# A change to a kernel

A Trainium2 kernel in raw Bass. Each change is traced through the code before it is run; then its result is given, and at the end why.

## The inputs

From the reference program:

~~~python
kernel_name = 'mk_perceiver_d1_seqx_r4_20a85d'
~~~

The reference program's inputs, by name, type and shape:

~~~text
x: float32 [8, 64, 256]
ctx_768: float32 [8, 1601, 192]
mask_BxS2_bk0: bool [8, 1601]
L0_xattn_ln_x_g: float32 [192]
L0_xattn_ln_x_b: float32 [192]
L0_xattn_ln_l_g: float32 [256]
L0_xattn_ln_l_b: float32 [256]
L0_xattn_qn_g: float32 [64]
L0_xattn_kn_g: float32 [64]
L0_xattn_Wq: float32 [256, 256]
L0_xattn_Wkv: float32 [512, 192]
L0_xattn_Wlkv: float32 [512, 256]
L0_xattn_Wo: float32 [256, 256]
L0_xattn_bo: float32 [256]
L0_attn_mu0: float32 [256]
L0_attn_W_x0: float32 [160, 256]
L0_attn_W_x2: float32 [256, 160]
L0_attn_x_bias: float32 [5, 256]
L0_attn_W_r: float32 [128, 256]
L0_attn_W_w1: float32 [64, 256]
L0_attn_W_w2: float32 [128, 64]
L0_attn_b_w2: float32 [128]
L0_attn_W_k: float32 [128, 256]
L0_attn_W_v: float32 [256, 256]
L0_attn_W_g: float32 [256, 256]
L0_attn_bonus: float32 [4, 32]
L0_attn_gn_weight: float32 [256]
L0_attn_gn_bias: float32 [256]
L0_attn_W_o: float32 [256, 256]
L0_ffn_gate_w: float32 [16, 256]
L0_ffn_e_bias: float32 [16]
L0_ffn_gate_proj: float32 [16, 128, 256]
L0_ffn_up_proj: float32 [16, 128, 256]
L0_ffn_down_proj: float32 [16, 256, 128]
L0_ffn_shared_gate_w: float32 [128, 256]
L0_ffn_shared_up_w: float32 [128, 256]
L0_ffn_shared_down_w: float32 [256, 128]
~~~

## The kernel

This version passes the check below. Parts that the changes do not touch are left out, as marked.

~~~python
from contextlib import ExitStack
import numpy as np
import concourse.bass as bass
from concourse import mybir
F32 = mybir.dt.float32
F32R = mybir.dt.float32r
BF16 = mybir.dt.bfloat16
U8 = mybir.dt.uint8
I32 = mybir.dt.int32
ALU = mybir.AluOpType
ACT = mybir.ActivationFunctionType
AX = mybir.AxisListType
P = 128
B, T, D = 8, 64, 256
S, DC = 1601, 192
H, DH = 4, 64
NT = B * T // P
# ... lines 18 to 22 left out
ROW = DC + 1
# ... lines 24 to 27 left out
NG = (FULL + 1) // 2 + 1
NPAIR = H // 2
NE, INTER, TOPK, TOPG, NGRP = 16, 128, 4, 2, 4
LEVELS = 6
TAKEN, NEVER = -2.0 ** 127, 2.0 ** 127
LN_EPS = 1e-5
# ... lines 34 to 55 left out
def build(nc, a, out):
    x_dram = a["x"].rearrange("b t d -> (b t) d").rearrange("(i p) d -> p i d", p=P)
    out_dram = out.rearrange("b t d -> (b t) d").rearrange("(i p) d -> p i d", p=P)
    with ExitStack() as ctx:
        def sb(name, shape, dt=F32):
            return ctx.enter_context(nc.sbuf_tensor(name, shape, dt))
        def sem(name):
            return ctx.enter_context(nc.semaphore(name))
        bank = ctx.enter_context(nc.psum_tensor("bank", [P, 8, 512], F32))
        ps = [bank[:, i, :] for i in range(8)]
        y_bank, misc = ps[6], ps[7]
        arena = sb("arena", [P, ARENA])
        def carve(at, *shapes, of=arena):
            views = []
            for shape in shapes:
                n = int(np.prod(shape[1:]))
                v = of[0:shape[0], at:at + n]
                if len(shape) == 3:
                    v = v.rearrange("p (a b) -> p a b", a=shape[1])
                if len(shape) == 4:
                    v = v.rearrange("p (a b c) -> p a b c", a=shape[1], b=shape[2])
                views.append(v)
                at += n
            assert at <= ARENA, at
            return (*views, at)
# ... lines 81 to 88 left out
        gu_part = [[split_a[:, 2 * i + part] for part in range(2)] for i in range(2)]
        down_part = [[split_a[:, 4 + i, part] for part in range(2)] for i in range(2)]
        x_part = [split_b[:, 2 * part:2 * part + 2] for part in range(2)]
        inter_part = [split_b[:, 4 + part] for part in range(2)]
        best = sb("best", [P, NT, 8])
        gbefore = sb("gbefore", [P, 16])
# ... lines 95 to 100 stand in the diff
        cols = sb("cols", [P, 23])
        lnl_g, lnl_b, mu0, bonus, qg, kg = (cols[:, i:j] for i, j in ((0, 2), (2, 4), (4, 6), (6, 7), (7, 8), (8, 9)))
        xbias = cols[:, 9:19].rearrange("p (c i) -> p c i", c=2)
        gnw, gnb = cols[:, 19:21], cols[:, 21:23]
        qkg = sb("qkg", [P, 1])
        wo = sb("wo", [P, 2, D])
# ... lines 107 to 121 left out
        X = sb("X", [P, NT, D])
        big = sb("big", [P, NT, D])
        st = sb("st", [P, NT, 6])
        mv = sb("mv", [P, NT, 2])
        rs = sb("rs", [P, NT])
# ... lines 127 to 131 left out
        *ctxT, at = carve(0, *[(P, 2, MROW)] * 2)
        xh0, xh1, at = carve(at, *[(P, FULL + 1, ROW)] * 2)
        *ksq, at = carve(at, *[(P, 2, D)] * 2)
        at_temp = 13056
        assert at <= at_temp
        xh2, xh3, at = carve(at_temp, *[(P, FULL + 1, ROW)] * 2)
# ... lines 138 to 144 stand in the diff
        cmv = sb("cmv", [P, 2, FULL + 1, 2])
        cve = sb("cve", [P, 2, FULL + 1])
        crs = sb("crs", [P, 2, FULL + 1])
        csd = sb("csd", [P, FULL + 1])
        sdT = sb("sdT", [FULL + 1, P])
        side_low = sb("side_low", [SMALL, 2, 256], F32R)
# ... lines 151 to 158 left out
        ysb, olat, yT, diag, mbc, row_max_part, _ = carve(0, (P, NPAIR, ROW), (P, NPAIR, P), (P, 2, NPAIR, P), (P, NPAIR, P), (P, D), (P, D), of=side)
        wt, xpb, fe, _ = carve(0, (65, B * T), (32, B * T), (P, 12, NT, NE), of=side)
        experts, at = carve(0, (P, NE + 1, 3 * 2 * INTER))
        ed = experts[:, :, 4 * INTER:]
        delta, at = carve(at, (P, 2, B * T))
        at_mixed = at
        *mixed, at_tmix = carve(at, *[(P, 2, B * T)] * 5)
        aT, _ = carve(at_mixed, (P, NT, H, P))
        sil0, sil1, inter0, inter1, at_pw = carve(at_mixed, *[(P, B * T)] * 4)
        sil, inter = [sil0, sil1], [inter0, inter1]
        *tmix, at = carve(at_tmix, *[(P, B * T)] * 2)
        on, _ = carve(at_tmix - 2 * 2 * B * T, (P, NT, D))
        rblk1, _ = carve(at_tmix, (P, H, NT, P // 2))
        xpa, rT, rkT, ew, vn, sgT, ex, ruk, rblk0, at = carve(
            at, (P, B * T), (P, B * T), (P, B * T), (P, NT, 128), (P, NT, D), (P, 2, B * T), (P, LEVELS, B * T), (P, B * T), (P, H, NT, P // 2))
        rhead = [wkv[:], big[:].rearrange("p i d -> p (i d)").rearrange("p (h k) -> p h k", h=2)]
        rblk = [rblk0, rblk1]
        acc = ex[:, 0:2, :].rearrange("p a (i d) -> p (a i) d", d=D)
        vd = delta.rearrange("p c k -> p (c k)").rearrange("p (i d) -> p i d", d=D)
        wv_mean = sb("wv_mean", [P, 2, 2 * H])
        dcoef = sb("dcoef", [P, NT, 4])
        hs = sb("hs", [P, 4, NT * H])
        fg = sb("fg", [P, 8, NT, NGRP])
        gw = sb("gw", [P, 3, NT, 16])
# ... lines 183 to 189 stand in the diff
        wkT_mm = sem("wkT_mm"); wkT_evac = sem("wkT_evac")
        lat_mm = sem("lat_mm"); vlat_mm = sem("vlat_mm"); vlat_evac = sem("vlat_evac")
        lat_sq = sem("lat_sq"); lat_ss = sem("lat_ss"); lat_r = sem("lat_r"); lat_n = sem("lat_n")
        lat_nT = sem("lat_nT"); lat_nT_evac = sem("lat_nT_evac"); lat_kT_evac = sem("lat_kT_evac")
        fold_mm = sem("fold_mm"); fold_high = sem("fold_high"); fold_low = sem("fold_low")
        refold_mm = sem("refold_mm"); refold_high = sem("refold_high"); refold_low = sem("refold_low"); key_twin = sem("key_twin")
        cstat = sem("cstat"); caggr = sem("caggr"); ctx_ready = sem("ctx_ready")
        sdT_mm = sem("sdT_mm"); sdT_evac = sem("sdT_evac")
        sd_rest = sem("sd_rest"); xs_split = sem("xs_split"); xs_rest = sem("xs_rest"); xs_early = sem("xs_early"); xs_small = sem("xs_small"); xs_side = sem("xs_side"); side_in = [sem(f"side_in{i}") for i in range(3)]
        k_mm = sem("k_mm"); k_sq = sem("k_sq"); k_ss = sem("k_ss"); k_r = sem("k_r"); s_norm = sem("s_norm"); s_max = sem("s_max")
        ls_mm = sem("ls_mm"); ls_evac = sem("ls_evac")
        max_ready = sem("max_ready"); maxT_mm = sem("maxT_mm"); max_diag = sem("max_diag"); mbc_mm = sem("mbc_mm"); mbc_evac = sem("mbc_evac")
        shifted = sem("shifted"); exp_done = sem("exp_done")
        y_part = sem("y_part"); y_mm = sem("y_mm"); y_evac = sem("y_evac"); olat_mm = sem("olat_mm"); olat_evac = sem("olat_evac")
        yT_mm = sem("yT_mm"); yT_evac = sem("yT_evac"); o_mm = sem("o_mm"); o_evac = sem("o_evac")
        res_mm = sem("res_mm"); res_add = sem("res_add")
        d_ready = sem("d_ready"); xx_ready = sem("xx_ready"); xp_mm = sem("xp_mm"); xp_act = sem("xp_act")
        wx2_zero = sem("wx2_zero"); wx2_in = sem("wx2_in"); mu_mm = sem("mu_mm"); mu_use = sem("mu_use"); mixed_even = sem("mixed_even"); mixed_odd = sem("mixed_odd")
        r_mm = sem("r_mm"); r_evac = sem("r_evac"); kk_mm = sem("kk_mm"); kk_evac = sem("kk_evac")
        w1_mm = sem("w1_mm"); w1_act = sem("w1_act"); w2_mm = sem("w2_mm"); w2_act = sem("w2_act")
        v_mm = sem("v_mm"); v_evac = sem("v_evac"); g_mm = sem("g_mm"); g_act = sem("g_act")
        e_mm = sem("e_mm"); e_act = sem("e_act"); ruk_ready = sem("ruk_ready"); dc_mm = sem("dc_mm")
        wv_centred = sem("wv_centred"); r_block = sem("r_block"); dc_evac = sem("dc_evac"); vd_ready = sem("vd_ready"); a_zero = sem("a_zero"); left_ready = sem("left_ready"); right_ready = sem("right_ready"); a_mm = sem("a_mm"); a_pick = sem("a_pick")
        av_mm = sem("av_mm"); o_sq = sem("o_sq")
        gn_var = sem("gn_var"); gn_r = sem("gn_r"); o_gated = sem("o_gated"); oT2_mm = sem("oT2_mm"); oT2_evac = sem("oT2_evac"); oT2_ready = sem("oT2_ready")
        gu_high = sem("gu_high"); gu_low = sem("gu_low"); ed_high = sem("ed_high"); ed_low = sem("ed_low")
        x_high = sem("x_high"); x_low = sem("x_low"); inter_high = sem("inter_high"); inter_low = sem("inter_low")
        gate_mm = sem("gate_mm"); gate_exp = sem("gate_exp"); comb_ready = sem("comb_ready")
        gu_mm = sem("gu_mm"); silu = sem("silu"); inter_ready = sem("inter_ready"); down_mm = sem("down_mm"); acc_done = sem("acc_done")
        pool_tick = sem("pool_tick"); vec_tick = sem("vec_tick")
# ... lines 220 to 240 left out
            return sn[(b // 2) % 2][lat_rows(b), FULL + 1, :]
        def key_banks(n):
            return (2, 4, 0)[n % 3]
        FOLD_BANK = (4, 5, 2, 3)
        def spare_bank(b):
# ... lines 246 to 252 stand in the diff
            return sn[1][:, 2 * i:2 * i + 2, :].rearrange("p a d -> p (a d)")
        @block.sync
        def _(sp):
            def load_context(b, part):
                full = a["ctx_768"][b, 0:FULL * P, :].rearrange("(p t) d -> p t d", t=FULL)
# ... lines 258 to 261 left out
            def load_turned(b, c):
# ... lines 263 to 268 left out
                if c == 1:
                    if b == 0:
                        sp.wait_ge(mask_ready, 1)
# ... lines 272 to 284 left out
            sp.dma_start(X[:], x_dram).then_inc(x_in, 16)
            for c in range(2):
                sp.dma_start(wkv_raw[0:CH[c], c, :], a["t_Wkv"][c * P:c * P + CH[c], :]).then_inc(setup_in, 16)
# ... lines 288 to 290 left out
            sp.dma_start(wq[:], a["t_Wq"].rearrange("(c p) n -> p c n", p=P)).then_inc(lat_in, 16)
            sp.dma_start(wlkv[:], a["t_Wlkv"].rearrange("(c p) n -> p c n", p=P)).then_inc(lat_in, 16)
            sp.wait_ge(pool_const, 1)
# ... lines 294 to 350 left out
            for i in range(NT):
                sp.wait_ge(acc_done, NE * NT + i + 1)
                sp.dma_start(out_dram[:, i, :], acc[:, i, :]).then_inc(stored, 16)
# ... lines 354 to 357 left out
        EXPERT = 3 * 16
        @block.gpsimd
        def _(pool):
            tick = [0]
            def then(ins):
                tick[0] += 1
# ... lines 364 to 370 stand in the diff
            for i in (0, 1):
                then(pool.memset(xh[i][:, :, DC:DC + 1], 1.0))
            pool.memset(qb[:], 0.0).then_inc(pool_const, 1)
            pool.wait_ge(pool_const, 1)
            def rstd(n):
                lo, hi = NORMS[n]
                pool.wait_ge(ln_aggr, n + 1)
                then(pool.tensor_scalar(rs[:, lo:hi], mv[:, lo:hi, 1], LN_EPS, None, ALU.add))
                pool.tensor_tensor(rs[:, lo:hi], rs[:, lo:hi], neg_half[:, 0:hi - lo], ALU.pow).then_inc(ln_rstd, 1)
            def context_scales(b):
                pool.wait_ge(caggr, 2 * b + 2)
                k = b % 2
                then(pool.tensor_scalar(cve[:, k], cmv[:, k, :, 1], LN_EPS, None, ALU.add))
                then(pool.tensor_tensor(crs[:, k], cve[:, k], neg_half[:, 0:FULL + 1], ALU.pow))
                if b:
                    pool.wait_ge(sdT_mm, b)
                pool.tensor_tensor(csd[:], cve[:, k], crs[:, k], ALU.mult).then_inc(ctx_ready, 2)
            def mask_bias():
                pool.wait_ge(mask_in_sem, 16)
                pool.tensor_scalar(mask_flat[:], mask_in[:], 1.0, -MASKED, ALU.subtract, ALU.mult).then_inc(mask_ready, 1)
            def latent_rms(half):
                pool.wait_ge(lat_ss, 4 * (half + 1))
                of_half = lambda v: v[:].rearrange("p (j x) -> p j x", j=2)[:, :, 2 * H * half:2 * H * (half + 1)]
                then(pool.tensor_scalar(of_half(qkr), of_half(qkss), 1.0 / DH, 1e-16, ALU.mult, ALU.max))
                pool.tensor_tensor(of_half(qkr), of_half(qkr), neg_half[:, 0:4 * H].rearrange("p (j x) -> p j x", j=2), ALU.pow).then_inc(lat_r, 1)
# ... lines 396 to 404 left out
                    pool.wait_ge(side_in[(n - 2) % 3], 32 * ((n - 2) // 3 + 1))
                pool.tensor_tensor(side_low[:, n % 2, 0:k], raw[0:SMALL, 1], v[0:SMALL, 2, 0:k].bitcast(F32), ALU.subtract).then_inc(xs_side, 1)
            def sd_low(b):
                pool.wait_ge(sdT_evac, b + 1)
                pool.tensor_tensor(sd_part[:, 1, :], sdT[:], sd_part[:, 0, :].bitcast(F32), ALU.subtract).then_inc(sd_rest, 1)
            def key_scales(n):
# ... lines 411 to 419 stand in the diff
            latent_rms(1)
            sd_low(0)
            split_rest(0)
            split_rest(1)
            for u in range(groups):
                b, g = divmod(u, NG)
# ... lines 426 to 431 left out
                key_scales(u)
                if u == 0:
                    pool.wait_ge(fold_mm, 4)
                    pool.wait_ge(vlat_mm, 2)
                    pool.wait_ge(lat_nT, 4)
                    for i in (2, 3):
# ... lines 438 to 447 stand in the diff
                pool.tensor_tensor(mixed[i][:, 1, :], tmix[1][:], xT[:, 1, :], ALU.add).then_inc(mixed_odd, 1)
                pool.wait_ge(mixed_odd, k + 1)
                if k == 3:
                    pool.wait_ge(r_mm, 1)
                    pool.wait_ge(w1_mm, 1)
# ... lines 453 to 456 left out
            pool.tensor_tensor(vd.rearrange("p i (h d) -> p (i h) d", h=H), vn.rearrange("p i (h d) -> p (i h) d", h=H),
                               dcoef[:].rearrange("p i h -> p (i h)").unsqueeze(2).broadcast_to([P, NT * H, DH]), ALU.mult).then_inc(vd_ready, 1)
            def gate_up_low(e):
                pool.wait_ge(gu_high, e + 1)
                pool.tensor_tensor(gu_part[e % 2][1].rearrange("p a b -> p (a b)"), experts[:, e, 0:512], gu_part[e % 2][0].rearrange("p a b -> p (a b)").bitcast(F32), ALU.subtract).then_inc(gu_low, 1)
            def down_low(e):
                pool.wait_ge(ed_high, e + 1)
                pool.tensor_tensor(down_part[e % 2][1], ed[:, e, :], down_part[e % 2][0].bitcast(F32), ALU.subtract).then_inc(ed_low, 1)
            for h in range(2):
                pool.wait_ge(gn_var, h + 1)
                part = slice(2 * H * h, 2 * H * (h + 1))
# ... lines 468 to 476 stand in the diff
                    gate_up_low(e + 2)
                if e + 1 < NE + 1:
                    down_low(e + 1)
        @block.tensor
        def _(pe):
            def mm(out_, l, r, start=True, stop=True, shared=False):
                return nc.tensor.matmul(out_, l, r, start=start, stop=stop, skip_group_check=shared)
            def keep_warm(to, n):
                for _ in range(n):
                    mm(to[:, 0:2 * P], ident[:], wo[:, 0, :])
            LATENT_BANK = (2, 3, 6, 7)
            def weight_sums():
                pe.wait_ge(pool_const, 1)
                pe.wait_ge(wkv_scaled, 1)
                for c in range(2):
                    mm(ps[4][:], ones[0:CH[c], :], wkv[0:CH[c], c, :], c == 0, c == 1)
                for c in range(2):
# ... lines 494 to 500 stand in the diff
                last.then_inc(tok_T, 1)
            def latent_queries(i):
                pe.wait_ge(tok_T_evac, 2)
                pe.wait_ge(lat_in, LATENT)
                to = ps[LATENT_BANK[i]]
                for c in range(2):
                    mm(to[:, 0:D], xT[:, c, i * P:(i + 1) * P], wq[:, c, :], c == 0, c == 1)
                for c in range(2):
                    last = mm(to[:, D:2 * D], xT[:, c, i * P:(i + 1) * P], wlkv[:, c, 0:D], c == 0, c == 1)
                last.then_inc(lat_mm, 1)
            def latent_values(k):
                for i in (2 * k, 2 * k + 1):
                    for c in range(2):
                        last = mm(ps[k][:, (i % 2) * D:(i % 2 + 1) * D], xT[:, c, i * P:(i + 1) * P], wlkv[:, c, D:2 * D], c == 0, c == 1)
                last.then_inc(vlat_mm, 1)
            def turn_queries():
                pe.wait_ge(lat_n, 2)
                for j in range(2):
                    for pair in range(NPAIR):
                        for i in range(NT):
                            last = nc.tensor.transpose(ps[LATENT_BANK[2 * j + pair]][:, i * P:(i + 1) * P], qk[:, j, i, pair * P:(pair + 1) * P], ident[:])
# ... lines 522 to 529 left out
            def turn_sd(b):
# ... lines 531 to 535 left out
                to = misc if b else ps[5]
# ... lines 537 to 544 left out
            def refold_queries(b):
# ... lines 546 to 549 left out
                for c in range(2):
                    for pair in range(NPAIR):
                        last = mm(misc[0:TWIN[c], (2 * c + pair) * P:(2 * c + pair + 1) * P], wkT[:, pair, c * P:c * P + TWIN[c]], qb[:, b * NPAIR + pair, :])
# ... lines 553 to 584 left out
            def turn_max(b):
# ... lines 586 to 594 left out
                for pair in range(NPAIR):
                    last = nc.tensor.transpose(misc[:, pair * P:(pair + 1) * P], row_max_part[:, pair * P:(pair + 1) * P], ident[:])
                last.then_inc(maxT_mm, 1)
            def spread_max(b):
                pe.wait_ge(max_diag, b + 1)
                mm(misc[:, 0:D], ones[:], diag[:].rearrange("p j k -> p (j k)")).then_inc(mbc_mm, 1)
            def context_sum(m):
# ... lines 602 to 611 left out
                if g == NG - 1:
                    for pair in range(NPAIR):
                        last = mm(y_bank[:, pair * D + ROW:pair * D + ROW + 1], lat_tile(b)[:, pair * P:(pair + 1) * P], ones[lat_rows(b), 0:1],
                                  False, pair == NPAIR - 1, shared=True)
                    last.then_inc(y_mm, 1)
            def latent_out(b):
# ... lines 618 to 623 left out
                for pair in range(NPAIR):
                    last = mm(misc[:, pair * P:(pair + 1) * P], lat_tile(b)[:, pair * P:(pair + 1) * P], vlat[lat_rows(b), b // 2, pair * P:(pair + 1) * P])
                last.then_inc(olat_mm, 1)
            def turn_sum(b):
# ... lines 628 to 631 left out
                for c in range(2):
                    for pair in range(NPAIR):
                        last = nc.tensor.transpose(misc[0:HEIGHT[c], (2 * c + pair) * P:(2 * c + pair + 1) * P], ysb[:, pair, c * P:c * P + HEIGHT[c]], ident[:])
                last.then_inc(yT_mm, 1)
            def head_out(b):
                pe.wait_ge(yT_evac, 2 * (b + 1))
                for pair in range(NPAIR):
                    to = misc[:, pair * P:(pair + 1) * P]
# ... lines 640 to 644 left out
            def project(i, to):
                pe.wait_ge(o_evac, 4 * (i + 1) if i else 8)
                if i == 0:
                    pe.wait_ge(mixer_in, MIXER)
                for c in range(NPAIR):
                    mm(to, oT[:, c, i * P:(i + 1) * P], wo[:, c, :], c == 0, False)
                last = mm(to, ones_row, bo[:], False, True)
# ... lines 652 to 658 stand in the diff
                last.then_inc(tok_T, 1)
            def first_rates(half):
                part = slice(half * 2 * P, (half + 1) * 2 * P)
                pe.wait_ge(xx_ready, 2 * (half + 1))
                for c in range(2):
                    mm(ps[2 * half][:, 0:2 * P], wx0[:, c, 0:P], mixed[0][:, c, part], c == 0, c == 1)
# ... lines 665 to 670 stand in the diff
                latent_queries(i)
            turn_key_weights()
            latent_values(0)
            latent_values(1)
            turn_sd(0)
            turn_queries()
            fold_queries()
            for u in range(steps):
# ... lines 679 to 685 left out
                if g == 0 and b == 6:
                    project(0, misc[:, 0:D])
                    project(1, misc[:, D:2 * D])
# ... lines 689 to 704 left out
                if g == 4 and b == 7:
                    pe.wait_ge(olat_evac, 6)
                    turn_tokens(0, misc)
# ... lines 708 to 890 left out
        def _(act):
# ... lines 892 to 900 left out
            def evac_values(k):
                act.wait_ge(vlat_mm, k + 1)
                A(vlat[:, 2 * k:2 * k + 2, :].rearrange("p i d -> p (i d)"), ps[k][:], ACT.Copy).then_inc(vlat_evac, 1)
            def evac_queries():
                act.wait_ge(qkg_ready, 1)
                for pair in range(NPAIR):
                    act.wait_ge(lat_nT, pair + 1)
                    for h in range(2):
                        part = slice(h * DH, (h + 1) * DH)
                        last = A(qb[part, pair::NPAIR, h * T:(h + 1) * T], ps[2 + pair][part, :].rearrange("p (b t) -> p b t", b=B), ACT.Copy,
                                 scale=qkg[part, 0:1])
                last.then_inc(lat_nT_evac, 1)
            def fold_high_part(j):
                pair, c = divmod(j, 2)
                act.wait_ge(fold_mm, j + 1)
                A(keyq[0:TWIN[c], 2 * c, 1:5, pair * P:(pair + 1) * P], ps[FOLD_BANK[j]][0:TWIN[c], :].rearrange("p (b q) -> p b q", b=4), ACT.Copy).then_inc(fold_high, 1)
            def refold_high_part(b):
                act.wait_ge(refold_mm, b - 3)
                for c in range(2):
                    last = A(keyq[0:TWIN[c], 2 * c, b % 4 + 1, :], misc[0:TWIN[c], 2 * c * P:2 * (c + 1) * P], ACT.Copy)
                last.then_inc(refold_high, 1)
            def twin(lo, hi):
                for j in range(2):
                    last = A(keyq[96:P, 2 + j, lo:hi, :], keyq[32 * j:32 * j + 32, 2, lo:hi, :].bitcast(F32), ACT.Copy)
                last.then_inc(key_twin, 1)
            def evac_sd(b):
# ... lines 927 to 929 left out
                A(sd_part[:, 0, :], (misc if b else ps[5])[0:FULL + 1, 0:P], ACT.Copy)
                A(sdT[:], (misc if b else ps[5])[0:FULL + 1, 0:P], ACT.Copy).then_inc(sdT_evac, 1)
            def split_high(n):
# ... lines 933 to 940 left out
                A(xs[n % 3][:, 0, 0:k], ctxT[b % 2][:, 0, 256 * g:256 * g + k], ACT.Copy).then_inc(xs_split, 1)
            def split_small(n):
# ... lines 943 to 946 left out
                A(xs[n % 3][0:96, 2:4, 0:k], ctxT[b % 2][0:96, 1:2, 256 * g:256 * g + k].broadcast_to([96, 2, k]), ACT.Copy).then_inc(xs_small, 1)
            def scale_context(n):
# ... lines 949 to 953 left out
                for t in tiles(g):
                    A(xh[b % 4][0:rows(t), t, 0:DC], xh[b % 4][0:rows(t), t, 0:DC], ACT.Copy, scale=crs[0:rows(t), b % 2, t:t + 1])
# ... lines 956 to 970 left out
            def evac_max(b):
# ... lines 972 to 974 left out
                A(mbc[:], misc[:, 0:D], ACT.Copy).then_inc(mbc_evac, 1)
            def evac_latent_scores(b):
# ... lines 977 to 980 left out
                A(lat_tile(b), spare_bank(b)[lat_rows(b), 0:D], ACT.Copy, scale=DH ** -0.5).then_inc(ls_evac, 1)
            def evac_turned_sum(b):
                act.wait_ge(yT_mm, b + 1)
                for c in range(2):
                    A(yT[0:HEIGHT[c], c, :, :], misc[0:HEIGHT[c], 2 * c * P:2 * (c + 1) * P].rearrange("p (j q) -> p j q", j=NPAIR), ACT.Copy).then_inc(yT_evac, 1)
            def evac_heads(b):
                act.wait_ge(o_mm, b + 1)
                for h in range(2):
                    part = slice(h * DH, (h + 1) * DH)
                    A(oT[part, :, b * T:(b + 1) * T], misc[part, 0:2 * P].rearrange("p (j k) -> p j k", j=NPAIR)[:, :, h * T:(h + 1) * T], ACT.Copy).then_inc(o_evac, 1)
            def evac_tokens(k, bank):
                act.wait_ge(tok_T, 2 + k)
                A(xT[:, :, (k % 2) * 2 * P:(k % 2 + 1) * 2 * P], bank[:].rearrange("p (c k) -> p c k", c=2), ACT.Copy).then_inc(tok_T_evac, 1)
            def first_tanh(half):
                part = slice(half * 2 * P, (half + 1) * 2 * P)
# ... lines 996 to 1001 stand in the diff
            act.wait_ge(wkT_mm, 1)
            A(wkT[:], ps[4][:, 0:388].rearrange("p (j k) -> p j k", j=NPAIR), ACT.Copy).then_inc(wkT_evac, 1)
            evac_values(0)
            evac_values(1)
            evac_sd(0)
# ... lines 1007 to 1014 left out
            for u in range(steps):
                b, g = divmod(u, NG)
                if g == 5 and b == 7:
                    evac_tokens(0, misc)
# ... lines 1019 to 1054 left out
            A(rT[:], ps[4][:], ACT.Copy).then_inc(r_evac, 1)
            for h in range(H):
                last = A(rhead[h // 2][:, h % 2, :], ps[4][:], ACT.Copy, scale=headsel[:, h:h + 1])
# ... lines 1058 to 1061 left out
            A(rkT[:], ps[6][:], ACT.Copy).then_inc(kk_evac, 1)
# ... lines 1063 to 1068 left out
            for j in range(2):
                act.wait_ge(v_mm, j + 1)
                A(vn[:, 2 * j:2 * j + 2, :], ps[j][:], ACT.Copy).then_inc(v_evac, 1)
                if j == 0:
                    act.wait_ge(dc_mm, 1)
                    A(dcoef[:].rearrange("p i h -> p (i h)"), ps[3][:, 0:NT * H], ACT.Copy).then_inc(dc_evac, 1)
# ... lines 1075 to 1077 left out
            def gate_up_high(e):
                if e >= 2:
                    act.wait_ge(gu_mm, 2 * (e - 1))
                A(gu_part[e % 2][0].rearrange("p a b -> p (a b)"), experts[:, e, 0:512], ACT.Copy).then_inc(gu_high, 1)
            def down_high(e):
                if e >= 2:
                    act.wait_ge(down_mm, 2 * (e - 1))
                A(down_part[e % 2][0], ed[:, e, :], ACT.Copy).then_inc(ed_high, 1)
# ... lines 1086 to 1089 left out
            for half in range(2):
                tl = slice(2 * half, 2 * half + 2)
                act.wait_ge(av_mm, half + 1)
                A(big[:, tl, :], ps[4 + half][:].rearrange("p (i d) -> p i d", i=2), ACT.Square).then_inc(o_sq, 1)
# ... lines 1094 to 1098 left out
            for half in range(2):
                evac_tokens(2 + half, ps[4 + half])
                part = slice(half * 2 * P, (half + 1) * 2 * P)
                A(x_part[0][:, :, part], ps[4 + half][:].rearrange("p (c k) -> p c k", c=2), ACT.Copy).then_inc(x_high, 1)
            act.wait_ge(gate_mm, 2)
            A(fe[:, 0], ps[6][:, 0:NT * NE], ACT.Exp, scale=-1.0).then_inc(gate_exp, 1)
            for e in range(NE + 1):
# ... lines 1106 to 1114 left out
                A(inter_part[0], inter[e % 2][:], ACT.Copy).then_inc(inter_high, 1)
# ... lines 1116 to 1118 left out
        def _(dve):
            V = nc.vector
            tick = [0]
            def then(ins):
                tick[0] += 1
                ins.then_inc(vec_tick, 1)
                dve.wait_ge(vec_tick, tick[0])
            def norm_stats(n, src):
                lo, hi = NORMS[n]
                for i in range(lo, hi):
                    V.bn_stats(st[:, i, :], src[:, i, :]).then_inc(ln_stats, 1)
                dve.wait_ge(ln_stats, normed(n))
                for i in range(lo, hi):
                    last = V.bn_aggr(mv[:, i, :], st[:, i, :])
                last.then_inc(ln_aggr, 1)
            def norm_apply(n, src, dst):
                dve.wait_ge(ln_rstd, n + 1)
                for i in range(*NORMS[n]):
                    V.tensor_scalar(dst[:, i, :], src[:, i, :], mv[:, i, 0:1], rs[:, i:i + 1], ALU.subtract, ALU.mult).then_inc(ln_out, 1)
            def norm_tokens(n, src, dst):
                norm_stats(n, src)
                norm_apply(n, src, dst)
            def group_stats(n):
                b, g = divmod(n, NG)
                if g == 0:
                    dve.wait_ge(ctx_in[b % 4][0], 16 * (b // 4 + 1))
                    if b >= 2:
                        dve.wait_ge(ctx_ready, 2 * (b - 1))
                if g == 3:
                    dve.wait_ge(ctx_in[b % 4][1], 32 * (b // 4 + 1))
                for i, t in enumerate(tiles(g)):
                    last = V.bn_stats(cst[0:rows(t), n % 2, i, :], xh[b % 4][0:rows(t), t, 0:DC])
                last.then_inc(cstat, 1)
                dve.wait_ge(cstat, n + 1)
                for i, t in enumerate(tiles(g)):
                    last = V.bn_aggr(cmv[0:rows(t), b % 2, t, :], cst[0:rows(t), n % 2, i, :])
                if g in (2, NG - 1):
                    last.then_inc(caggr, 1)
            def latent_sums(i):
                dve.wait_ge(lat_sq, i + 1)
                sq = kn_sq(i).rearrange("p (j h d) -> p j h d", j=2, h=H)
                for j in range(2):
                    V.tensor_reduce(qkss[:, (j * NT + i) * H:(j * NT + i + 1) * H], sq[:, j], AX.X, ALU.add).then_inc(lat_ss, 1)
            def scale_latents(half):
                dve.wait_ge(lat_r, half + 1)
                for i in (2 * half, 2 * half + 1):
                    for j in range(2):
                        last = V.tensor_tensor(qk[:, j, i, :].rearrange("p (h d) -> p h d", h=H),
                                               ps[(2, 3, 6, 7)[i]][:, j * D:(j + 1) * D].rearrange("p (h d) -> p h d", h=H),
                                               qkr[:, (j * NT + i) * H:(j * NT + i + 1) * H].unsqueeze(2).broadcast_to([P, H, DH]), ALU.mult)
# ... lines 1169 to 1180 left out
            def refold_low_part(b):
                dve.wait_ge(refold_high, b - 3)
                for c in range(2):
                    last = V.tensor_tensor(keyq[0:HEIGHT[c], 2 * c + 1, b % 4 + 1, :], misc[0:HEIGHT[c], 2 * c * P:2 * (c + 1) * P],
# ... lines 1185 to 1192 left out
            def key_sums(n):
# ... lines 1194 to 1198 left out
                then(V.tensor_reduce(kss[0:r, n % 2, 0:k].rearrange("p t h -> p (t h)"), ksq[n % 2][0:r, 0:k, :].rearrange("p t (h d) -> p (t h) d", h=H), AX.X, ALU.add))
                if g == 0:
                    dve.wait_ge(ctx_ready, 2 * (b + 1))
                V.scalar_tensor_tensor(kg_[0:r, n % 2, 0:k], cve[0:r, b % 2, 2 * g:2 * g + k].unsqueeze(2).broadcast_to([r, k, H]), DH * 1e-16,
                                       kss[0:r, n % 2, 0:k], ALU.mult, ALU.max).then_inc(k_ss, 1)
            def norm_scores(n):
# ... lines 1205 to 1209 left out
                V.tensor_tensor(sn[b % 2][0:r, 2 * g:2 * g + k, :].rearrange("p t (h q) -> p t h q", h=H),
                                bank[0:r, key_banks(n):key_banks(n) + k, D:2 * D].rearrange("p t (h q) -> p t h q", h=H),
                                kr[0:r, n % 2, 0:k].unsqueeze(3).broadcast_to([r, k, H, T]), ALU.mult).then_inc(s_norm, 1)
# ... lines 1213 to 1232 left out
            def max_diagonal(b):
                dve.wait_ge(maxT_mm, b + 1)
                then(V.tensor_reduce(qmax[:], misc[:, 0:D].rearrange("p (j k) -> p j k", j=NPAIR), AX.X, ALU.max))
                V.tensor_tensor(diag[:], ident[:].unsqueeze(1).broadcast_to([P, NPAIR, P]), qmax[:].unsqueeze(2).broadcast_to([P, NPAIR, P]), ALU.mult).then_inc(max_diag, 1)
# ... lines 1237 to 1246 left out
            def evac_sum(b):
                dve.wait_ge(y_mm, b + 1)
                y = y_bank.rearrange("p (j d) -> p j d", j=NPAIR)
                then(V.tensor_reduce(lsum[:], y[:, :, DC:ROW + 1], AX.X, ALU.add))
# ... lines 1251 to 1253 left out
                V.tensor_tensor(ysb[:], y[:, :, 0:ROW], rl[:].unsqueeze(2).broadcast_to([P, NPAIR, ROW]), ALU.mult).then_inc(y_evac, 1)
            def evac_latent_out(b):
                dve.wait_ge(olat_mm, b + 1)
                if b:
                    dve.wait_ge(o_mm, b)
                V.tensor_tensor(olat[:], misc[:, 0:2 * P].rearrange("p (j d) -> p j d", j=NPAIR), rl[:].unsqueeze(2).broadcast_to([P, NPAIR, P]), ALU.mult).then_inc(olat_evac, 1)
            def residual_stats(half, from_):
                tl = slice(2 * half, 2 * half + 2)
# ... lines 1262 to 1268 stand in the diff
                for c in range(2):
                    xv = xT[:, c, part].rearrange("p (b t) -> p b t", t=T)
                    dv = delta[:, c, part].rearrange("p (b t) -> p b t", t=T)
                    V.tensor_tensor(dv[:, :, 1:T], xv[:, :, 0:T - 1], xv[:, :, 1:T], ALU.subtract)
                    V.tensor_scalar(dv[:, :, 0:1], xv[:, :, 0:1], -1.0, None, ALU.mult).then_inc(d_ready, 1)
                for c in range(2):
                    dve.wait_ge(d_ready, 2 * half + c + 1)
                    V.scalar_tensor_tensor(mixed[0][:, c, part], delta[:, c, part], mu0[:, c:c + 1], xT[:, c, part], ALU.mult, ALU.add).then_inc(xx_ready, 1)
# ... lines 1277 to 1279 left out
            V.memset(raw(keyq[SMALL:96, 3, :, :]), 0.0).then_inc(keyq_const, 1)
            dve.wait_ge(keyq_const, 1)
            dve.wait_ge(x_in, 16)
            norm_stats(0, X)
            dve.wait_ge(setup_in, SETUP)
            for c in range(2):
# ... lines 1286 to 1297 stand in the diff
            last.then_inc(wkv_ready, 1)
            V.tensor_copy(wkv[SMALL:SMALL + 2, 1, :], ps[5][0:2, :]).then_inc(wkv_ready, 2)
            dve.wait_ge(wkv_ready, 3)
            for c in range(2):
                V.tensor_copy(keyq[0:TWIN[c], 2 * c, 0, :], wkv[0:TWIN[c], c, 0:D]).then_inc(wk_split, 1)
            dve.wait_ge(wk_split, 2)
            for c in range(2):
                V.tensor_tensor(keyq[0:HEIGHT[c], 2 * c + 1, 0, :], wkv[0:HEIGHT[c], c, 0:D], keyq[0:HEIGHT[c], 2 * c, 0, :].bitcast(F32), ALU.subtract)
# ... lines 1306 to 1312 stand in the diff
            scale_latents(0)
            scale_latents(1)
            evac_latent_keys()
            for j in range(4):
                fold_low_part(j)
            for n in range(NG, LEAD):
                group_stats(n)
            for u in range(steps):
                b, g = divmod(u, NG)
                if u == 6 * NG + 1:
# ... lines 1323 to 1329 stand in the diff
                    evac_latent_out(b - 2)
                if u < groups:
                    key_sums(u)
                if u + 2 in EARLY:
                    early_low(u + 2)
                if g == 0 and 2 <= b <= 5:
# ... lines 1336 to 1340 left out
                if g in (2, 3) and 0 <= u - SHIFT < groups:
                    shift_scores(u - SHIFT)
                if 0 <= u - 1 < groups:
                    norm_scores(u - 1)
                    running_max(u - 1)
                if u + LEAD < groups:
# ... lines 1347 to 1353 stand in the diff
            then(V.tensor_reduce(wv_mean[:, 0, :], by_head(wv), AX.X, ALU.add))
            then(V.tensor_scalar(wv_mean[:, 1, :], wv_mean[:, 0, :], 1.0 / DH, None, ALU.mult))
            V.tensor_tensor(by_head(wv), by_head(wv), wv_mean[:, 1, :].unsqueeze(2).broadcast_to([P, 2 * H, DH]), ALU.subtract).then_inc(wv_centred, 1)
            for k, i in enumerate(ORDER):
                for c in range(2):
                    s = 2 * k + c
# ... lines 1360 to 1362 left out
                    V.scalar_tensor_tensor(tmix[c][:], ps[s % 4][:], xbias[:, c, i:i + 1], delta[:, c, :], ALU.add, ALU.mult).then_inc(mu_use, 1)
                    if c == 1:
                        dve.wait_ge(mu_use, s)
                        V.tensor_tensor(mixed[i][:, 0, :], tmix[0][:], xT[:, 0, :], ALU.add).then_inc(mixed_even, 1)
# ... lines 1367 to 1369 left out
            V.scalar_tensor_tensor(ruk[:], rT[:], bonus[:, 0:1], rkT[:], ALU.mult, ALU.mult).then_inc(ruk_ready, 1)
            def left_side(lv):
# ... lines 1372 to 1374 left out
                V.tensor_tensor(left(ex[:, lv, :]), left(ex[:, lv, :]), left(rkT), ALU.mult).then_inc(left_ready, 1)
            def right_side(lv):
# ... lines 1377 to 1385 left out
                for k in range(2):
                    last = V.tensor_tensor(rblk[lv % 2][:, 2 * k:2 * k + 2].rearrange("p h i q -> p h (i q)").rearrange("p h (n m) -> p h n m", m=m),
                                           each.unsqueeze(1).broadcast_to([P, 2, B * T // (2 * m), m]),
                                           rhead[k].rearrange("p h (n s m) -> p h n s m", s=2, m=m)[:, :, :, 1], ALU.mult)
# ... lines 1390 to 1401 left out
            def variance(half):
                dve.wait_ge(o_sq, half + 1)
                V.tensor_reduce(hs[:, 1, 2 * H * half:2 * H * (half + 1)], heads(big, half), AX.X, ALU.add).then_inc(gn_var, 1)
            def normalise(half):
                part = slice(2 * H * half, 2 * H * (half + 1))
                dve.wait_ge(gn_r, half + 1)
                V.tensor_tensor(heads(on, half), ps[4 + half][:].rearrange("p (x d) -> p x d", d=DH),
                                hs[:, 2, part].unsqueeze(2).broadcast_to([P, 2 * H, DH]), ALU.mult).then_inc(o_gated, 1)
            def gate(half):
                dve.wait_ge(oT2_evac, 2 * (half + 1))
                dve.wait_ge(g_act, 2)
                part = slice(half * 2 * P, (half + 1) * 2 * P)
                V.tensor_tensor(oT2[:, :, part], oT2[:, :, part], sgT[:, :, part], ALU.mult).then_inc(oT2_ready, 1)
            def residual_mixer(half):
                tl = slice(2 * half, 2 * half + 2)
# ... lines 1417 to 1426 stand in the diff
                V.tensor_tensor(x_part[1][:, :, part], xT[:, :, part], x_part[0][:, :, part].bitcast(F32), ALU.subtract).then_inc(x_low, 1)
            dve.wait_ge(e_act, NT)
            left_side(1)
            right_side(1)
            dve.wait_ge(a_zero, 1)
            for lv in range(LEVELS):
# ... lines 1433 to 1445 left out
            def gated(e):
                dve.wait_ge(silu, e + 1)
                dve.wait_ge(gu_mm, 2 * e + 2)
                V.tensor_tensor(inter[e % 2][:], sil[e % 2][:], ps[2 * (e % 2) + 1][:], ALU.mult).then_inc(inter_ready, 1)
# ... lines 1450 to 1452 left out
            def accumulate(e, tls):
                for i in tls:
# ... lines 1455 to 1458 left out
                    if e >= 1:
                        V.scalar_tensor_tensor(acc[:, i, :], y, fe[:, 7, i, e - 1:e], acc[:, i, :], ALU.mult, ALU.add).then_inc(acc_done, 1)
                    else:
                        V.tensor_tensor(acc[:, i, :], acc[:, i, :], y, ALU.add).then_inc(acc_done, 1)
# ... lines 1463 to 1465 left out
            then(V.tensor_scalar(flat(1), flat(0), 1.0, None, ALU.add))
            then(V.reciprocal(flat(2), flat(1)))
            then(V.tensor_tensor(F(3), F(2), ebias[:].unsqueeze(1).broadcast_to([P, NT, NE]), ALU.add))
# ... lines 1469 to 1478 left out
            then(V.tensor_tensor(G(7), G(4), G(5), ALU.add))
            def ranks(src, n, table, w_, dst):
# ... lines 1481 to 1485 left out
                then(V.tensor_tensor(m_(1), m_(1), table.unsqueeze(1).broadcast_to([P, NT, n * n]), ALU.mult))
                then(V.tensor_tensor(m_(1), m_(1), m_(0), ALU.add))
                then(V.tensor_reduce(dst, w_[1].rearrange("p i a b -> p (i a) b"), AX.X, ALU.add))
# ... lines 1489 to 1491 left out
            then(V.tensor_tensor(flat(4).rearrange("p (g e) -> p g e", e=4), q4, G(1).broadcast_to([P, NT * NGRP, 4]), ALU.mult))
# ... lines 1493 to 1501 left out
            then(V.tensor_scalar(flat(5), flat(4), 0.0, None, ALU.add))
# ... lines 1503 to 1511 left out
            then(V.scalar_tensor_tensor(flat(6), flat(8), TAKEN, flat(2), ALU.is_equal, ALU.mult))
            then(V.tensor_reduce(hs[:, 0, 0:NT], F(6), AX.X, ALU.add))
            then(V.tensor_scalar(hs[:, 0, 4:4 + NT], hs[:, 0, 0:NT], 1e-20, None, ALU.add))
            then(V.reciprocal(hs[:, 0, 8:8 + NT], hs[:, 0, 4:4 + NT]))
            then(V.tensor_scalar(hs[:, 0, 12:12 + NT], hs[:, 0, 8:8 + NT], 2.5, None, ALU.mult))
            then(V.tensor_tensor(F(7), F(6), hs[:, 0, 12:12 + NT].unsqueeze(2).broadcast_to([P, NT, NE]), ALU.mult))
# ... lines 1518 to 1524 left out
def kernel(**inputs):
# ... lines 1526 to 1530 left out
    twice = lambda k: np.concatenate([f[k], f[k]])[:, None]
# ... lines 1532 to 1535 left out
    arrays["v_cols"] = np.ascontiguousarray(np.concatenate(
        [halves("L0_xattn_ln_l_g", P), halves("L0_xattn_ln_l_b", P), halves("L0_attn_mu0", P), f["L0_attn_bonus"].reshape(P, 1),
         twice("L0_xattn_qn_g"), twice("L0_xattn_kn_g"), f["L0_attn_x_bias"].reshape(5, 2, P).transpose(2, 1, 0).reshape(P, 10),
# ... lines 1539 to 1550 left out
    arrays["p_mask"] = np.ascontiguousarray(np.concatenate([lead, mask[:, FULL * P:], np.ones((B, MROW - S), np.int32)], axis=1).reshape(P, MPIECE))
# ... lines 1552 to 1561 left out
~~~

## The check

Each version is built for the chip and then run in the instruction-level simulator with its race detector on. The run must end, and the outputs must be finite and agree with the reference within bounds. A version can fail by a data race, a semaphore race, a deadlock, NaN or inf, wrong values, a read of memory that it has not written, or a refusal by the build. The simulator fills memory that was never written with NaN and refuses most reads of bytes that still belong to an earlier tile.

## Change 1, to the kernel above

~~~diff
--- before.py
+++ after.py
@@ -95,6 +95,8 @@
         neg_half = sb("neg_half", [P, 64])
         ones = sb("ones", [P, P])
         ones_row = ones[0:1, :]
+        early_out = sb("early_out", [P, 1])
+        twice = sb("twice", [P, 2, NT])
         wkv = sb("wkv", [P, 2, 2 * D])
         lnx = sb("lnx", [P, 6])
         lnx_g, lnx_b = lnx[:, 0:2], lnx[:, 2:6]
@@ -138,7 +140,7 @@
         xh = [xh0, xh1, xh2, xh3]
         *sn, at = carve(at, *[(P, FULL + 2, D)] * 2)
         vlat, qb, part_max, at = carve(at, (P, NT, D), (P, B * NPAIR, P), (P, 2, D))
-        xn, wkv_raw, wq, wlkv, qk, _ = carve(at_temp, (P, NT, D), (P, 2, 2 * D), (P, 2, D), (P, 2, 2 * D), (P, 2, NT, D))
+        wkv_raw, wq, wlkv, qk, _ = carve(at_temp, (P, 2, 2 * D), (P, 2, D), (P, 2, 2 * D), (P, 2, NT, D))
         klT = big[:].rearrange("p i d -> p (i d)").rearrange("p (a k) -> p a k", a=NPAIR)
         wkT = sb("wkT", [P, NPAIR, 194])
         cst = sb("cst", [P, 2, 2, 6])
@@ -183,7 +185,7 @@
         x_in = sem("x_in"); lat_in = sem("lat_in"); setup_in = sem("setup_in"); mixer_in = sem("mixer_in"); expert_in = sem("expert_in")
         ctx_in = [[sem(f"ctx_in{i}_{k}") for k in range(2)] for i in range(4)]; ctxT_in = [sem(f"ctxT_in{i}") for i in range(2)]; sd_in = [sem(f"sd_in{i}") for i in range(2)]
         mask_in_sem = sem("mask_in_sem"); stored = sem("stored")
-        pool_const = sem("pool_const"); mask_ready = sem("mask_ready")
+        pool_const = sem("pool_const"); ones_ready = sem("ones_ready"); mask_ready = sem("mask_ready")
         ln_stats = sem("ln_stats"); ln_aggr = sem("ln_aggr"); ln_rstd = sem("ln_rstd"); ln_out = sem("ln_out")
         tok_T = sem("tok_T"); tok_T_evac = sem("tok_T_evac")
         wkv_scaled = sem("wkv_scaled"); wkv_sums = sem("wkv_sums"); wkv_ready = sem("wkv_ready"); keyq_const = sem("keyq_const"); qkg_ready = sem("qkg_ready"); wk_split = sem("wk_split")
@@ -246,7 +248,7 @@
             return ps[key_banks(b * NG - 1) + 1] if b else misc
         block = ctx.enter_context(nc.Block())
         ORDER = [1, 0, 2, 3, 4]
-        NORMS = [(0, NT), (0, NT), (0, 2), (2, 4), (0, 2), (2, 4)]
+        NORMS = [(0, NT), (0, 2), (2, 4), (0, 2), (2, 4)]
         def normed(n):
             return sum(hi - lo for lo, hi in NORMS[:n + 1])
         def kn_sq(i):
@@ -364,7 +366,8 @@
                 ins.then_inc(pool_tick, 1)
                 pool.wait_ge(pool_tick, tick[0])
             then(pool.memset(neg_half[:], -0.5))
-            then(pool.memset(ones[:], 1.0))
+            pool.memset(ones[:], 1.0).then_inc(ones_ready, 1)
+            pool.wait_ge(ones_ready, 1)
             for i in range(2):
                 then(pool.memset(ctxT[i][SMALL:96, 1, :], 0.0))
             then(pool.memset(cmv[:].rearrange("p a t k -> p (a t k)"), 1.0))
@@ -411,9 +414,18 @@
                 pool.wait_ge(k_ss, n + 1)
                 r, k = shape(n)
                 pool.tensor_tensor(kr[0:r, n % 2, 0:k], kg_[0:r, n % 2, 0:k], neg_half[0:r, 0:4 * k].rearrange("p (t h) -> p t h", h=H), ALU.pow).then_inc(k_r, 1)
+            def rstd_twice():
+                pool.wait_ge(ln_aggr, 1)
+                v, w = twice[:, 0], twice[:, 1]
+                then(pool.tensor_scalar(v, mv[:, :, 1], LN_EPS, None, ALU.add))
+                then(pool.tensor_tensor(v, v, neg_half[:, 0:NT], ALU.pow))
+                then(pool.tensor_tensor(w, v, v, ALU.mult))
+                then(pool.tensor_tensor(w, w, mv[:, :, 1], ALU.mult))
+                then(pool.tensor_scalar(w, w, LN_EPS, None, ALU.add))
+                then(pool.tensor_tensor(w, w, neg_half[:, 0:NT], ALU.pow))
+                pool.tensor_tensor(rs[:], v, w, ALU.mult).then_inc(ln_rstd, 1)
+            rstd_twice()
             mask_bias()
-            rstd(0)
-            rstd(1)
             then(pool.memset(wx2a[:], 0.0))
             context_scales(0)
             latent_rms(0)
@@ -438,10 +450,10 @@
                         last = pool.memset(xh[i][:, :, DC:DC + 1], 1.0)
                     last.then_inc(wx2_zero, 1)
                 if u == 6 * NG + 1:
-                    rstd(2)
-            rstd(3)
+                    rstd(1)
+            rstd(2)
             pool.wait_ge(o_evac, 2 * B)
-            pool.wait_ge(ln_rstd, 4)
+            pool.wait_ge(ln_rstd, 3)
             then(pool.memset(wt[64:65, :], 1.0))
             for k, i in enumerate(ORDER):
                 pool.wait_ge(mu_use, 2 * k + 2)
@@ -468,9 +480,9 @@
                 then(pool.tensor_scalar(hs[:, 2, part], hs[:, 1, part], 1.0 / DH, LN_EPS, ALU.mult, ALU.add))
                 pool.tensor_tensor(hs[:, 2, part], hs[:, 2, part], neg_half[:, 0:2 * H], ALU.pow).then_inc(gn_r, 1)
             gate_up_low(0)
+            rstd(3)
+            gate_up_low(1)
             rstd(4)
-            gate_up_low(1)
-            rstd(5)
             down_low(0)
             for e in range(NE + 1):
                 if e + 2 < NE + 1:
@@ -494,7 +506,7 @@
                     last = mm(ps[5][0:2, :], lnx_b[0:CH[c], 2 * c:2 * c + 2], wkv_raw[0:CH[c], c, :], c == 0, c == 1)
                 last.then_inc(wkv_sums, 1)
             def turn_latents():
-                pe.wait_ge(ln_out, 2 * NT)
+                pe.wait_ge(ln_out, NT)
                 for i in range(NT):
                     for c in range(2):
                         last = nc.tensor.transpose(ps[c][:, i * P:(i + 1) * P], big[:, i, c * P:(c + 1) * P], ident[:])
@@ -652,7 +664,7 @@
                 if i % 2:
                     last.then_inc(res_mm, 1)
             def turn_tokens(k, to):
-                pe.wait_ge(ln_out, normed(2 + k))
+                pe.wait_ge(ln_out, normed(1 + k))
                 for i in (2 * (k % 2), 2 * (k % 2) + 1):
                     for c in range(2):
                         last = nc.tensor.transpose(to[:, c * 2 * P + (i % 2) * P:c * 2 * P + (i % 2 + 1) * P], big[:, i, c * P:(c + 1) * P], ident[:])
@@ -665,6 +677,9 @@
                 for c in range(2):
                     last = mm(ps[2 * half + 1][0:32, 0:2 * P], wx0[:, c, P:160], mixed[0][:, c, part], c == 0, c == 1)
                 last.then_inc(xp_mm, 1)
+            pe.wait_ge(ones_ready, 1)
+            for _ in range(24):
+                mm(misc[:, 0:P], ones[:], ones[:])
             weight_sums()
             turn_latents()
             for i in range(NT):
@@ -996,6 +1011,8 @@
                 act.wait_ge(xp_mm, half + 1)
                 A(xpa[:, part], ps[2 * half][:, 0:2 * P], ACT.Tanh).then_inc(xp_act, 1)
                 A(xpb[:, part], ps[2 * half + 1][0:32, 0:2 * P], ACT.Tanh).then_inc(xp_act, 1)
+            act.wait_ge(ones_ready, 1)
+            A(early_out[:], ones[:, 0:1], ACT.Copy)
             evac_latents()
             for i in range(NT):
                 square_latents(i)
@@ -1262,7 +1279,7 @@
                 dve.wait_ge(res_mm, half + 1)
                 V.tensor_tensor(X[:, tl, :], X[:, tl, :], from_.rearrange("p (i d) -> p i d", i=2), ALU.add).then_inc(res_add, 1)
                 dve.wait_ge(res_add, half + 1)
-                norm_stats(2 + half, X)
+                norm_stats(1 + half, X)
             def differences(half):
                 dve.wait_ge(tok_T_evac, 3 + half)
                 part = slice(half * 2 * P, (half + 1) * 2 * P)
@@ -1286,12 +1303,9 @@
                 last = V.tensor_scalar(wkv[0:CH[c], c, :], wkv_raw[0:CH[c], c, :], lnx_g[0:CH[c], c:c + 1], None, ALU.mult)
             last.then_inc(wkv_scaled, 1)
             V.tensor_tensor(qkg[:], qg[:], kg[:], ALU.mult).then_inc(qkg_ready, 1)
-            norm_apply(0, X, xn)
-            dve.wait_ge(ln_out, NT)
-            norm_stats(1, xn)
+            dve.wait_ge(pool_const, 1)
             group_stats(0)
-            group_stats(1)
-            norm_apply(1, xn, big)
+            norm_apply(0, X, big)
             dve.wait_ge(wkv_sums, 1)
             for c in range(2):
                 last = V.scalar_tensor_tensor(wkv[0:CH[c], c, :], ps[4][0:CH[c], :], -1.0 / DC, wkv[0:CH[c], c, :], ALU.mult, ALU.add)
@@ -1306,7 +1320,7 @@
             for j in range(2):
                 last = V.tensor_copy(keyq[96:P, 2 + j, 0, :], keyq[32 * j:32 * j + 32, 2, 0, :].bitcast(F32))
             last.then_inc(wk_split, 1)
-            for n in range(2, NG):
+            for n in range(1, NG):
                 group_stats(n)
             for i in range(NT):
                 latent_sums(i)
@@ -1323,7 +1337,7 @@
                     residual_stats(0, misc)
                 if u == 7 * NG + 2:
                     dve.wait_ge(ls_mm, B)
-                    norm_apply(2, X, big)
+                    norm_apply(1, X, big)
                 if g not in (2, 3) and 0 <= u - SHIFT < groups:
                     shift_scores(u - SHIFT)
                 if g == 4 and 2 <= b <= B + 1:
@@ -1347,7 +1361,7 @@
                     group_stats(u + LEAD)
             differences(0)
             residual_stats(1, ps[5])
-            norm_apply(3, X, big)
+            norm_apply(2, X, big)
             differences(1)
             dve.wait_ge(mixer_in, MIXER)
             by_head = lambda v: v[:].rearrange("p c (h d) -> p (c h) d", h=H)
@@ -1417,10 +1431,10 @@
                 dve.wait_ge(res_mm, 3 + half)
                 V.tensor_tensor(acc[:, tl, :], X[:, tl, :], ps[2 + half][:].rearrange("p (i d) -> p i d", i=2), ALU.add).then_inc(res_add, 1)
                 dve.wait_ge(res_add, 3 + half)
-                norm_stats(4 + half, acc)
+                norm_stats(3 + half, acc)
                 if half:
                     tokens_low(0)
-                norm_apply(4 + half, acc, big)
+                norm_apply(3 + half, acc, big)
             def tokens_low(half):
                 dve.wait_ge(x_high, half + 1)
                 part = slice(half * 2 * P, (half + 1) * 2 * P)
~~~

### Trace

1. The hunks, in order.
 - New SBUF tensors `early_out` [P,1] and `twice` [P,2,NT].
 - `xn` leaves the carve at `at_temp`, so `wkv_raw`, `wq`, `wlkv` and `qk` move down by NT*D = 1024 words.
 - New semaphore `ones_ready`.
 - `NORMS` loses one (0, NT) entry, so later indices drop by one.
 - The `ones` memset signals `ones_ready` instead of `pool_tick`.
 - `rstd_twice` replaces `rstd(0)` and `rstd(1)` and runs before `mask_bias`.
 - Pool uses `rstd(1)` to `rstd(4)` and waits `ln_rstd` for 3.
 - `turn_latents` waits `ln_out` for NT; `turn_tokens` waits `normed(1 + k)`.
 - PE gains 24 matmuls into `misc` (bank 7).
 - ACT gains a copy of `ones[:, 0:1]`.
 - DVE applies one norm instead of two, waits `pool_const` before `group_stats(0)`, and moves `group_stats(1)` into the later loop.

2. Is the merged norm the same function? Old: y = (x-m)v with v = (var+eps)^-0.5, then a second norm of y. The mean of y is 0 and its variance is var*v². New: `w` is v*v, then times `mv[:, :, 1]`, plus LN_EPS, to the power -0.5, and `rs` = v*w. `norm_apply(0, X, big)` gives (x-m)*v*w. The removed lines had no affine step between the norms, so the values agree up to rounding.

3. Are the dependent pool steps ordered? The Trainium skill's GPSIMD page says consecutive Pool instructions are no barrier between cores. Each of the first six goes through `then`, which waits for `pool_tick`; the seventh increments `ln_rstd`. All operands are SBUF fp32 [128,4], and `mv[:, :, 1]` is a stride-2 view. `v` is written before it is read, and `w` likewise. `neg_half` was filled under `then` earlier. `twice` inside `build` does not meet the lambda of that name in `kernel`.

4. Counts, with NORMS = (0,4),(0,2),(2,4),(0,2),(2,4).
 - `normed`: 4, 6, 8, 10, 12. `ln_stats` rises by 4, 2, 2, 2, 2 and meets each wait.
 - `ln_aggr`: `norm_stats(0)` gives 1 and `rstd_twice` waits for 1. `norm_stats(1)` gives 2 and `rstd(1)` waits for 2. The last is 5, for `rstd(4)`.
 - `ln_rstd`: 1 from `rstd_twice`, 2 and 3 from `rstd(1)` and `rstd(2)`; the pool wait for 3 follows `rstd(2)`. `norm_apply(n)` waits n+1, from 1 to 5.
 - `ln_out`: 4 after the first apply, which `turn_latents` needs. `turn_tokens(0)` needs 6, k=1 needs 8, k=3 needs 12; the applies deliver exactly these.
 Left-out lines might name these semaphores too; the printed users all agree.

5. Reuse of `mv` and `rs`. Does `norm_stats(1)` overwrite `mv[:, 0:2]` while Pool still reads it? DVE has passed `ln_rstd` 1 in `norm_apply(0)`, and that increment follows all pool reads. `rstd(1)` writes `rs[:, 0:2]` after `ln_aggr` 2, which DVE raises after its reads in `norm_apply(0)`; columns 2:4 follow the same chain. The removed `dve.wait_ge(ln_out, NT)` served only `norm_stats(1, xn)`, which is gone.

6. `group_stats(0)` now precedes `norm_apply(0)`. It writes `cmv`, which Pool fills with 1.0; the old order came through `ln_rstd`. Is anything left to order the two? The new `dve.wait_ge(pool_const, 1)` does: the `cmv` memset is waited by `then` before the `qb` memset that raises `pool_const`. The ones column of `xh` lies outside `0:DC`. Groups still run 0, 1, ... 6 (NG = 7 for FULL = 12), so `cstat` n+1, the `cst` slots n%2 and `caggr` at g = 2 and 6 keep their order.

7. Can the new order deadlock? Pool's `rstd_twice` needs `ln_aggr` 1, which DVE gives after `x_in` and its own `keyq_const`, before `group_stats(0)`. `mask_bias` now follows it, and SP waits `mask_ready` inside `load_turned(0, 1)`. X is issued by SP before `sp.wait_ge(pool_const, 1)`, and a turned load into `ctxT` would naturally come after that wait; the call lines are left out. DVE then waits `ctx_in[0][0]`, a load that the old code also required before `norm_apply(1)` could feed PE. `wkv_scaled` is raised before that wait, so `weight_sums` proceeds. Pool reaches `context_scales(0)` and waits `caggr` 2; DVE gets there after `wkv_sums` and `wk_split`, neither of which shows a need for later pool work. No cycle appears.

8. Arena addresses. `xh2` and `xh3` take 13*193 = 2509 words each: 13056 to 15565 and 15565 to 18074. New: `wkv_raw` 13056-14080, `wq` 14080-14592, `wlkv` 14592-15616, `qk` 15616-17664. The end drops from 18688 to 17664, so the tail of `qk` leaves `sn[0]`. `wlkv` now lies mostly under `xh2`, where before it lay only under `xh3`. Could the load of context 2 overwrite it before `latent_values` reads it? The pool memset of both ones columns waits `fold_mm` 4, `vlat_mm` 2 and `lat_nT` 4, which cover every last reader: PE issues weight sums, queries and values before the folds. The SP waits before loading contexts 2 and 3 are left out. A wait shared by the two, or one on `wx2_zero`, would cover it; this stays the open point.

9. Warm-up matmuls. PE waits `ones_ready` 1, raised by the memset of `ones` itself. Both operands are SBUF fp32 [128,128], and the output is 128 fp32 columns in one bank. Nobody reads this result. The next user of bank 7 is `latent_queries(3)` on PE itself; the tensor engine page says matmuls complete in program order, and that group opens with start=True. ACT reads bank 7 only after `lat_mm`. This closes.

10. ACT copy: it waits `ones_ready`, reads one initialised column and writes `early_out`, which nothing reads. Pool's own wait for `ones_ready` keeps `ones` ahead of `pool_const` for the other readers. One increment meets three waits, with no ambiguity.

11. `norm_apply(0, X, big)`: X is loaded under `x_in`, and `big` has no printed earlier reader. `klT` aliases `big`, but those latent keys are produced after `turn_latents` has read it. Added SBUF is 36 bytes a partition before padding; no total can be formed.

12. Weighing. No fault is found in the counts, the arithmetic or the orders. The riskiest new access is the `cmv` write of the earlier `group_stats(0)`, closed by `dve.wait_ge(pool_const, 1)`. The remaining doubt is the unprinted guard on loading `xh2` over `wlkv`, which would show as a race. The forecast is that the version passes.

Verdict before the run: it passes the check (chance of passing: 87 in 100).

### Result

The version passed the check. It also gave the right result on a Trainium2 chip.

## Why change 1 passed

A near version failed with a data race:

~~~text
RaceCondition: Single-core race (core 0)
WRITE(cmv) without proper synchronization with prior op WRITE(cmv) which is Pool instruction #9, but this WRITE is only synchronized with Pool instructions through #4.
Prior Instruction I-392 :  PL Memset wait:S[pool_tick]>=3 out=[dt.float32@cmv_set:[[52, 128], [1, 52]]] mode=Const constant=1065353216  update:S[pool_tick]++1
Current Instruction I-4259 : DVE BNStatsAggregate wait:S[cstat]>=1 out=[dt.float32@cmv_set:[[52, 128], [1, 2]]] in=[dt.float32@cst_set:[[24, 128], [1, 6]]] 
~~~

From that version to this one:

~~~diff
--- before.py
+++ after.py
@@ -1304,4 +1304,5 @@
             last.then_inc(wkv_scaled, 1)
             V.tensor_tensor(qkg[:], qg[:], kg[:], ALU.mult).then_inc(qkg_ready, 1)
+            dve.wait_ge(pool_const, 1)
             group_stats(0)
             norm_apply(0, X, big)
~~~

The place most easily broken is the reordered statistics. Pool fills `cmv` with 1.0, and DVE's `group_stats(0)` writes means and variances into the same tensor with `bn_aggr`. Before the change, `norm_apply(0, X, xn)` came first. Its `dve.wait_ge(ln_rstd, n + 1)` could be met only after Pool had waited for its own fills, so it ordered the two writes without saying so.

The change puts `group_stats(0)` ahead of `norm_apply(0, X, big)`, so that wait now comes too late. `dve.wait_ge(pool_const, 1)` replaces it: the `cmv` memset goes through `then`, whose wait precedes the `qb` memset that raises `pool_const`.

The near version differs only by lacking this line. Its message names the same pair: the Pool Memset I-392 writing `cmv` and the DVE BNStatsAggregate I-4259 waiting only on `cstat`, with DVE synchronised through Pool instruction #4 while the memset is #9. A late memset could replace statistics by 1.0; that damage is not run.

The deciding rule, that two engines' writes to the same bytes need a wait between them, comes from the message and from the Trainium skill's architecture page, where engines synchronise only through semaphores. The merged norm holds because its seven Pool steps are each waited for and the renumbered counts agree.

The trace in hindsight. The forecast was right. Step 6 decided it: it asked what still ordered the `cmv` writes after the move, noted that the old order came through `ln_rstd`, and closed on the `pool_const` wait, which is exactly what the near version lacks. Recounted: `normed` 4, 6, 8, 10, 12; `qk` ending at 17664; seven Pool steps; 36 added bytes. 

Five steps leaned on left-out lines. Step 4 did so for other users of the renumbered semaphores, step 7 for where SP loads the turned context, step 8 for the guard on loading over `wlkv`, step 9 for the first ACT read of bank 7, and step 11 for earlier readers of `big`. The pass settles, for the simulator, step 8's open doubt about a race and step 7's about a deadlock. The chip run gave the right result, which is not proof of ordering there.

To carry over. When work moves ahead of a wait on its own engine, list which other engine's initial fills that wait had been ordering, and check that another wait before the moved work, reached only after those fills complete, still covers them.
